# A change to a kernel

A Trainium2 kernel in raw Bass. Each change is traced through the code before it is run; then its result is given, and at the end why.

## The inputs

From the reference program:

~~~python
kernel_name = 'mk_conv_seq_d1_conv_nchw256_r4_248427'
_drawn_inputs = setup_inputs
def setup_inputs(seed: int=0):
    np.random.seed(seed)
    _w = jnp.asarray
    def _rec_inputs():
        import jax
        import jax.numpy as jnp
        _gk = jax.random.key(seed)
        x = 7.22e-05 + 1 * jax.random.normal(jax.random.fold_in(_gk, 1), (8, 64, 16, 16), jnp.float32)
        return x
    x = _rec_inputs()
    def _L0_conv_setup():
        import jax, jax.numpy as jnp
        import numpy as np
        EPS = 1e-05
        GROUPS = 32
        def group_norm(x, w, b):
            B, C, H, W = x.shape
            g = GROUPS
            xr = x.reshape(B, g, C // g, H * W)
            mean = xr.mean(axis=(2, 3), keepdims=True)
            var = xr.var(axis=(2, 3), keepdims=True)
            h = ((xr - mean) / jnp.sqrt(var + EPS)).reshape(B, C, H, W)
            return h * w[None, :, None, None] + b[None, :, None, None]
        key = jax.random.key(seed)
        ks = jax.random.split(key, 7)
        B, C, H, W = (8, 64, 16, 16)
        d = C // 8
        x = jax.random.normal(ks[0], (B, C, H, W), dtype=jnp.float32)
        norm_w = 1.0 + 0.1 * jax.random.normal(ks[1], (C,), dtype=jnp.float32)
        norm_b = 0.1 * jax.random.normal(ks[2], (C,), dtype=jnp.float32)
        s = 1.0 / np.sqrt(C)
        Wq = jax.random.normal(ks[3], (d, C), dtype=jnp.float32) * s
        Wk = jax.random.normal(ks[4], (d, C), dtype=jnp.float32) * s
        Wv = jax.random.normal(ks[5], (C, C), dtype=jnp.float32) * s
        Wproj = jax.random.normal(ks[6], (C, C), dtype=jnp.float32) * s
        gamma = jnp.full((1,), 0.5, dtype=jnp.float32)
        return {'x': x, 'norm_w': norm_w, 'norm_b': norm_b, 'Wq': Wq, 'Wk': Wk, 'Wv': Wv, 'Wproj': Wproj, 'gamma': gamma}
    _L0_conv_all = _L0_conv_setup()
    _L0_conv_in = {k: v for k, v in _L0_conv_all.items() if k in ('norm_w', 'norm_b', 'Wq', 'Wk', 'Wv', 'Wproj', 'gamma')}
    del _L0_conv_all
    return {'x': x, 'L0_conv_norm_w': _L0_conv_in['norm_w'], 'L0_conv_norm_b': _L0_conv_in['norm_b'], 'L0_conv_Wq': _L0_conv_in['Wq'], 'L0_conv_Wk': _L0_conv_in['Wk'], 'L0_conv_Wv': _L0_conv_in['Wv'], 'L0_conv_Wproj': _L0_conv_in['Wproj'], 'L0_conv_gamma': _L0_conv_in['gamma']}
def setup_inputs(seed=0):
    import zlib
    import numpy as np
    out = dict(_drawn_inputs(seed))
    spreads = {}
    factors = {'L0_conv_norm_w': 2.878}
    for name, (base, spread) in spreads.items():
        noise = np.random.default_rng([zlib.crc32(name.encode()), seed]).standard_normal(out[name].shape)
        drawn = base * np.exp(spread * noise) if base else spread * noise
        out[name] = jnp.asarray(drawn.astype(out[name].dtype))
    for name, factor in factors.items():
        out[name] = (out[name] * factor).astype(out[name].dtype)
    return out
~~~

## The kernel

This version passes the check below.

~~~python
from contextlib import ExitStack
import concourse.bass as bass
from concourse import mybir
ALU = mybir.AluOpType
ACT = mybir.ActivationFunctionType
AX_X = mybir.AxisListType.X
F32 = mybir.dt.float32
F32R = mybir.dt.float32r
BF16 = mybir.dt.bfloat16
B, C, HH, WW = 8, 64, 16, 16
N = HH * WW
GROUPS = 32
CPG = C // GROUPS
D = C // 8
EPS = 1e-5
SCALE = float(D) ** -0.5
P = 128
PAIRS = B // 2
QUADS = B // 4
UW = 2 * C
PARTS = 4
ROWS = PARTS * D
NH = N // P
NORM_W, NORM_B, GAMMA, QMASK, KMASK = range(5)
WQ = KMASK + 1
WK = WQ + 2 * ROWS
WV = WK + 2 * ROWS
WPROJ = WV + P
PACK_COLS = WPROJ + P
WARM = (8, 6, 4)
def build_attention(nc, x, pack, out):
    x_pairs = x.rearrange("(j s) c n -> j (s c) n", s=2)
    out_pairs = out.rearrange("(j s) c n -> j (s c) n", s=2)
    with ExitStack() as ctx:
        def sb(name, shape, dt=F32):
            return ctx.enter_context(nc.sbuf_tensor(name, shape, dt))
        def bank(name):
            return ctx.enter_context(nc.psum_tensor(name, [P, 512], F32))
        def sem(name):
            return ctx.enter_context(nc.semaphore(name))
        X = sb("X", [P, PAIRS, N])
        par = sb("par", [P, PACK_COLS])
        zeros = sb("zeros", [P, 512], BF16)
        neg_half_g = sb("neg_half_g", [P, P])
        ident = sb("ident", [P, P])
        ident_r = sb("ident_r", [P, P], F32R)
        neg_ones = sb("neg_ones", [P, P], F32R)
        exponent = sb("exponent", [P, 2])
        warm_exp = sb("warm_exp", [P, 1])
        stats = sb("stats", [P, PAIRS, 6])
        mv = sb("mv", [P, PAIRS, 2])
        dev = sb("dev", [P, PAIRS])
        dev2 = sb("dev2", [P, PAIRS])
        var = sb("var", [P, PAIRS])
        negm_w = sb("negm_w", [P, PAIRS])
        rstd = sb("rstd", [P, PAIRS])
        mul = sb("mul", [P, PAIRS])
        add = sb("add", [P, PAIRS])
        H = sb("H", [P, PAIRS, N])
        WU = sb("WU", [P, P])
        QKhi = sb("QKhi", [P, QUADS, 2 * N], F32R)
        Qs = sb("Qs", [P, QUADS, N], F32R)
        Ks = sb("Ks", [P, QUADS, N], F32R)
        U = sb("U", [P, PAIRS, NH, 2, UW])
        mx = sb("mx", [P, PAIRS, 2, NH])
        MXC = sb("MXC", [P, PAIRS, NH, P], F32R)
        MXT = sb("MXT", [P, PAIRS, N], F32R)
        E = sb("E", [P, B, NH, N])
        rec = sb("rec", [P, PAIRS, NH * 2])
        Z = sb("Z", [P, PAIRS, NH, 2, C])
        Y = sb("Y", [P, PAIRS, N])
        bank_qk = [bank("qk0"), bank("qk1")]
        bank_m = bank("bank_m")
        bank_u = bank("bank_u")
        bank_st = [bank("st0"), bank("st1")]
        bank_s = [bank("s0"), bank("s1")]
        bank_gn = bank_st[1]
        bank_pv = [bank_qk[0], bank_u]
        bank_t = bank_qk[1]
        x_in = [sem(f"x_in{j}") for j in range(PAIRS)]
        par_in = sem("par_in")
        zeros_set, mxc_zeroed, neg_g_set, ident_set = sem("zeros_set"), sem("mxc_zeroed"), sem("neg_g_set"), sem("ident_set")
        exponent_set, identr_set = sem("exponent_set"), sem("identr_set")
        ones_set, pool_chain = sem("ones_set"), sem("pool_chain")
        stats_done, mv_done, group_stats = sem("stats_done"), sem("mv_done"), sem("group_stats")
        dev_done, dev2_done, var_done, negm_w_done = sem("dev_done"), sem("dev2_done"), sem("var_done"), sem("negm_w_done")
        rstd_done, mul_done, add_done = sem("rstd_done"), sem("mul_done"), sem("add_done")
        h_dve, h_act = sem("h_dve"), sem("h_act")
        wu_ready, wu_kept = sem("wu_ready"), sem("wu_kept")
        qk_ready, qk_high, qk_stacked = sem("qk_ready"), sem("qk_high"), sem("qk_stacked")
        u_ready, u_kept = sem("u_ready"), sem("u_kept")
        s_ready, max_done, max_high, max_cols = sem("s_ready"), sem("max_done"), sem("max_high"), sem("max_cols")
        max_turned, max_rows = sem("max_turned"), sem("max_rows")
        st_ready, exp_done = sem("st_ready"), sem("exp_done")
        pv_ready, rec_done, z_done, turned = sem("pv_ready"), sem("rec_done"), sem("z_done"), sem("turned")
        y_done, y_out = sem("y_done"), sem("y_out")
        block = ctx.enter_context(nc.Block())
        @block.sync
        def _(sp):
            for j in (0, 2, 3):
                sp.dma_start(X[:, j, :], x_pairs[j]).then_inc(x_in[j], 16)
            for j in range(PAIRS):
                sp.wait_ge(y_done, j + 1)
                sp.dma_start(out_pairs[j], Y[:, j, :]).then_inc(y_out, 16)
            sp.wait_ge(y_out, 16 * PAIRS)
        @block.gpsimd
        def _(pool):
            nc.gpsimd.memset(ident[:], 0.0).then_inc(pool_chain, 1)
            nc.gpsimd.memset(neg_half_g[:], -1.0 / CPG).then_inc(pool_chain, 1)
            pool.wait_ge(pool_chain, 1)
            nc.gpsimd.affine_select(out=ident[:], in_=ident[:], compare_op=ALU.not_equal, fill=1.0, base=0,
                                    pattern=[[-1, P]], channel_multiplier=1).then_inc(ident_set, 1)
            blocks = neg_half_g[:].rearrange("p (g c) -> p g c", c=CPG)
            pool.wait_ge(pool_chain, 2)
            nc.gpsimd.affine_select(out=blocks, in_=blocks, compare_op=ALU.is_ge, fill=0.0, base=0,
                                    pattern=[[-CPG, P // CPG], [0, CPG]], channel_multiplier=1).then_inc(pool_chain, 1)
            pool.wait_ge(pool_chain, 3)
            nc.gpsimd.affine_select(out=blocks, in_=blocks, compare_op=ALU.is_ge, fill=0.0, base=CPG - 1,
                                    pattern=[[CPG, P // CPG], [0, CPG]], channel_multiplier=-1).then_inc(neg_g_set, 1)
            nc.gpsimd.memset(exponent[:], -0.5).then_inc(exponent_set, 1)
            nc.gpsimd.memset(neg_ones[:].bitcast(F32), -1.0).then_inc(ones_set, 1)
            nc.gpsimd.memset(MXC[:].rearrange("p j h c -> p (j h c)").bitcast(F32), 0.0).then_inc(mxc_zeroed, 1)
            nc.gpsimd.memset(U[:].rearrange("p j h s c -> p (j h s) c")[:, :, C:UW], 1.0).then_inc(ones_set, 1)
            pool.wait_ge(exponent_set, 1)
            for q in range(QUADS):
                two = slice(2 * q, 2 * q + 2)
                pool.wait_ge(var_done, q + 1)
                nc.gpsimd.tensor_tensor(rstd[:, two], var[:, two], exponent[:], ALU.pow).then_inc(rstd_done, 1)
        @block.scalar
        def _(act):
            act.dma_start(X[:, 1, :], x_pairs[1]).then_inc(x_in[1], 16)
            act.dma_start(par[:], pack).then_inc(par_in, 16)
            act.wait_ge(zeros_set, 1)
            nc.scalar.activation(warm_exp[:], zeros[:, 0:1], ACT.Exp)
            def keep_high(q):
                act.wait_ge(qk_ready, q + 1)
                for t in range(2):
                    cols = slice(t * N, (t + 1) * N)
                    nc.scalar.copy(QKhi[:, q, cols], bank_qk[q][:, cols]).then_inc(qk_high, 1)
            def norm_odd(q):
                j = 2 * q + 1
                act.wait_ge(add_done, 2 * (q + 1))
                act.wait_ge(x_in[j], 16)
                nc.scalar.activation(H[:, j, :], X[:, j, :], ACT.Identity, bias=add[:, j:j + 1],
                                     scale=mul[:, j:j + 1]).then_inc(h_act, 1)
            def keep_u(q):
                act.wait_ge(u_ready, q + 1)
                nc.scalar.copy(U[:, 2 * q:2 * q + 2, :, :, 0:C].rearrange("p j h s c -> p (j h s) c"),
                               bank_u[:].rearrange("p (g c) -> p g c", c=C)).then_inc(u_kept, 1)
            def keep_max_rows(p):
                act.wait_ge(max_turned, p + 1)
                half = (p % 2) * N
                nc.scalar.copy(MXT[:, p, :], bank_m[:, half:half + N]).then_inc(max_rows, 1)
            def exps(b):
                act.wait_ge(st_ready, b + 1)
                nc.scalar.activation(E[:, b, :, :].rearrange("p h n -> p (h n)"), bank_st[b % 2][:], ACT.Exp,
                                     scale=SCALE).then_inc(exp_done, 1)
            def keep_wu():
                act.wait_ge(wu_ready, 1)
                nc.scalar.activation(WU[:], bank_m[:, 0:P], ACT.Copy,
                                     scale=par[:, GAMMA:GAMMA + 1]).then_inc(wu_kept, 1)
            act.wait_ge(ident_set, 1)
            nc.scalar.copy(ident_r[:], ident[:]).then_inc(identr_set, 1)
            norm_odd(0)
            keep_wu()
            norm_odd(1)
            keep_high(0)
            keep_u(0)
            keep_high(1)
            keep_u(1)
            for p in range(PAIRS):
                keep_max_rows(p)
                exps(2 * p)
                exps(2 * p + 1)
        @block.vector
        def _(dve):
            nc.vector.memset(zeros[:], 0.0).then_inc(zeros_set, 1)
            def channel_stats(q):
                for j in (2 * q, 2 * q + 1):
                    dve.wait_ge(x_in[j], 16)
                    nc.vector.bn_stats(stats[:, j, :], X[:, j, :]).then_inc(stats_done, 1)
                for j in (2 * q, 2 * q + 1):
                    dve.wait_ge(stats_done, j + 1)
                    nc.vector.bn_aggr(mv[:, j, :], stats[:, j, :]).then_inc(mv_done, 1)
            def group_var(q):
                two = slice(2 * q, 2 * q + 2)
                dve.wait_ge(group_stats, q + 1)
                neg = bank_gn[:, 4 * q:4 * q + 4].rearrange("p (j t) -> p t j", t=2)
                nc.vector.tensor_tensor(dev[:, two], neg[:, 0, :], mv[:, two, 0], ALU.add).then_inc(dev_done, 1)
                dve.wait_ge(dev_done, q + 1)
                nc.vector.tensor_tensor(dev2[:, two], dev[:, two], dev[:, two], ALU.mult).then_inc(dev2_done, 1)
                dve.wait_ge(dev2_done, q + 1)
                nc.vector.scalar_tensor_tensor(out=var[:, two], in0=dev2[:, two], scalar=EPS, in1=neg[:, 1, :],
                                               op0=ALU.add, op1=ALU.subtract).then_inc(var_done, 1)
                if q == 0:
                    dve.wait_ge(par_in, 16)
                nc.vector.tensor_scalar(negm_w[:, two], neg[:, 0, :], par[:, NORM_W:NORM_W + 1], None,
                                        ALU.mult).then_inc(negm_w_done, 1)
            def affine(q):
                j = 2 * q
                dve.wait_ge(rstd_done, q + 1)
                nc.vector.tensor_scalar(mul[:, j:j + 2], rstd[:, j:j + 2], par[:, NORM_W:NORM_W + 1], None,
                                        ALU.mult).then_inc(mul_done, 1)
                dve.wait_ge(negm_w_done, q + 1)
                for i in range(2):
                    nc.vector.tensor_scalar(add[:, j + i:j + i + 1], negm_w[:, j + i:j + i + 1],
                                            rstd[:, j + i:j + i + 1], par[:, NORM_B:NORM_B + 1], ALU.mult,
                                            ALU.add).then_inc(add_done, 1)
                dve.wait_ge(mul_done, q + 1)
                dve.wait_ge(add_done, 2 * q + 1)
                nc.vector.tensor_scalar(H[:, j, :], X[:, j, :], mul[:, j:j + 1], add[:, j:j + 1], ALU.mult,
                                        ALU.add).then_inc(h_dve, 1)
            def stack(q):
                for t, (dst, mask) in enumerate(((Qs, QMASK), (Ks, KMASK))):
                    dve.wait_ge(qk_high, 2 * q + 2)
                    cols = slice(t * N, (t + 1) * N)
                    nc.vector.scalar_tensor_tensor(out=dst[:, q, :], in0=QKhi[:, q, cols].bitcast(F32),
                                                   scalar=par[:, mask:mask + 1], in1=bank_qk[q][:, cols],
                                                   op0=ALU.mult, op1=ALU.add).then_inc(qk_stacked, 1)
            def row_max(b):
                dve.wait_ge(s_ready, b + 1)
                nc.vector.tensor_reduce(mx[:, b // 2, b % 2, :], bank_s[b % 2][:].rearrange("p (h m) -> p h m", h=NH),
                                        AX_X, ALU.max).then_inc(max_done, 1)
            def split_max(p):
                r = 2 * ROWS * (p % 2)
                high = MXC[:, p, :, r:r + ROWS + 1:ROWS].rearrange("p h s -> p s h")
                low = MXC[:, p, :, r + 1:r + ROWS + 2:ROWS].rearrange("p h s -> p s h")
                if p == 0:
                    dve.wait_ge(mxc_zeroed, 1)
                dve.wait_ge(max_done, 2 * p + 2)
                nc.vector.tensor_copy(high, mx[:, p, :, :]).then_inc(max_high, 1)
                dve.wait_ge(max_high, p + 1)
                nc.vector.tensor_tensor(low, mx[:, p, :, :], high.bitcast(F32), ALU.subtract).then_inc(max_cols, 1)
            def normalize(p):
                dve.wait_ge(pv_ready, p + 1)
                pv = bank_pv[p % 2][:].rearrange("p (g c) -> p g c", c=P)
                nc.vector.reciprocal(rec[:, p, :].unsqueeze(2), pv[:, :, C:C + 1]).then_inc(rec_done, 1)
                dve.wait_ge(rec_done, p + 1)
                nc.vector.tensor_tensor(Z[:, p, :, :, :].rearrange("p h s c -> p (h s) c"), pv[:, :, 0:C],
                                        rec[:, p, :].unsqueeze(2).to_broadcast([P, NH * 2, C]),
                                        ALU.mult).then_inc(z_done, 1)
            def residual(p):
                dve.wait_ge(turned, p + 1)
                half = (p % 2) * N
                nc.vector.tensor_tensor(Y[:, p, :], bank_t[:, half:half + N], X[:, p, :], ALU.add).then_inc(y_done, 1)
            channel_stats(0)
            group_var(0)
            channel_stats(1)
            affine(0)
            group_var(1)
            affine(1)
            stack(0)
            row_max(0)
            row_max(1)
            split_max(0)
            stack(1)
            for p in range(1, PAIRS):
                row_max(2 * p)
                row_max(2 * p + 1)
                split_max(p)
                if p == PAIRS - 1:
                    normalize(0)
            for p in range(PAIRS):
                if p > 0:
                    normalize(p)
                residual(p)
        @block.tensor
        def _(pe):
            pe.wait_ge(zeros_set, 1)
            def keep_warm(n):
                for _ in range(n):
                    nc.tensor.matmul(bank_s[0][:], zeros[:, 0:P], zeros[:], start=True, stop=True)
            def weights_u():
                pe.wait_ge(par_in, 16)
                nc.tensor.matmul(bank_m[:, 0:P], par[:, WV:WV + P], par[:, WPROJ:WPROJ + P], start=True,
                                 stop=True).then_inc(wu_ready, 1)
            def group_stats_of(q):
                if q == 0:
                    pe.wait_ge(neg_g_set, 1)
                pe.wait_ge(mv_done, 2 * q + 2)
                nc.tensor.matmul(bank_gn[:, 4 * q:4 * q + 4], neg_half_g[:],
                                 mv[:, 2 * q:2 * q + 2, :].rearrange("p j t -> p (j t)"), start=True,
                                 stop=True).then_inc(group_stats, 1)
            def project_qk(q):
                if q == 0:
                    pe.wait_ge(par_in, 16)
                pe.wait_ge(h_dve, q + 1)
                pe.wait_ge(h_act, q + 1)
                for t, w in enumerate((WQ, WK)):
                    for i, j in enumerate((2 * q, 2 * q + 1)):
                        mm = nc.tensor.matmul(bank_qk[q][2 * ROWS * i:2 * ROWS * (i + 1), t * N:(t + 1) * N],
                                              par[:, w:w + 2 * ROWS], H[:, j, :], start=True, stop=True)
                mm.then_inc(qk_ready, 1)
            def project_u(q):
                if q == 0:
                    pe.wait_ge(wu_kept, 1)
                else:
                    pe.wait_ge(u_kept, q)
                for i, j in enumerate((2 * q, 2 * q + 1)):
                    for h in range(NH):
                        k = (i * NH + h) * P
                        mm = nc.tensor.matmul(bank_u[:, k:k + P], H[:, j, h * P:(h + 1) * P], WU[:], start=True,
                                              stop=True)
                mm.then_inc(u_ready, 1)
            def scores_by_query(p):
                if p % 2 == 0:
                    pe.wait_ge(qk_stacked, p + 2)
                if p >= 1:
                    pe.wait_ge(max_done, 2 * p)
                for h in range(NH):
                    for b in (2 * p, 2 * p + 1):
                        r = ROWS * (b % 4)
                        mm = nc.tensor.matmul(bank_s[b % 2][:, h * N:(h + 1) * N],
                                              Qs[r:r + ROWS, b // 4, h * P:(h + 1) * P], Ks[r:r + ROWS, b // 4, :],
                                              start=True, stop=True)
                        if h == NH - 1:
                            mm.then_inc(s_ready, 1)
            def turn_max(p):
                if p == 0:
                    pe.wait_ge(identr_set, 1)
                else:
                    pe.wait_ge(max_rows, p)
                pe.wait_ge(max_cols, p + 1)
                half = (p % 2) * N
                for h in range(NH):
                    mm = nc.tensor.matmul(bank_m[:, half + h * P:half + (h + 1) * P], MXC[:, p, h, :], ident_r[:],
                                          start=True, stop=True)
                mm.then_inc(max_turned, 1)
            def scores_by_key(p):
                if p >= 1:
                    pe.wait_ge(exp_done, 2 * p)
                for h in range(NH):
                    for b in (2 * p, 2 * p + 1):
                        r = ROWS * (b % 4)
                        nc.tensor.matmul(bank_st[b % 2][:, h * N:(h + 1) * N], Ks[r:r + ROWS, b // 4, h * P:(h + 1) * P],
                                         Qs[r:r + ROWS, b // 4, :], start=(h == 0), stop=False, skip_group_check=True)
                if p == 0:
                    pe.wait_ge(ones_set, 1)
                pe.wait_ge(max_rows, p + 1)
                for h in range(NH):
                    for b in (2 * p, 2 * p + 1):
                        r = ROWS * (b % 4)
                        mm = nc.tensor.matmul(bank_st[b % 2][:, h * N:(h + 1) * N], neg_ones[r:r + 2, :],
                                              MXT[r:r + 2, p, :], start=False, stop=(h == NH - 1),
                                              skip_group_check=True)
                        if h == NH - 1:
                            mm.then_inc(st_ready, 1)
            def weigh_values(p):
                if p == 0:
                    pe.wait_ge(ones_set, 2)
                if p % 2 == 0:
                    pe.wait_ge(u_kept, p // 2 + 1)
                if p >= 2:
                    pe.wait_ge(z_done, p - 1)
                for s in range(2):
                    b = 2 * p + s
                    pe.wait_ge(exp_done, b + 1)
                    for h in range(NH):
                        k = (2 * h + s) * P
                        for m in range(NH):
                            mm = nc.tensor.matmul(bank_pv[p % 2][:, k:k + UW], E[:, b, m, h * P:(h + 1) * P],
                                                  U[:, p, m, s, :], start=(m == 0), stop=(m == NH - 1))
                mm.then_inc(pv_ready, 1)
            def turn_output(p):
                pe.wait_ge(z_done, p + 1)
                if p >= 1:
                    pe.wait_ge(y_done, p)
                half = (p % 2) * N
                for h in range(NH):
                    mm = nc.tensor.transpose(bank_t[:, half + h * P:half + (h + 1) * P],
                                             Z[:, p, h, :, :].rearrange("p s c -> p (s c)"), ident[:])
                mm.then_inc(turned, 1)
            keep_warm(WARM[0])
            group_stats_of(0)
            weights_u()
            keep_warm(WARM[1])
            group_stats_of(1)
            project_qk(0)
            project_u(0)
            scores_by_query(0)
            project_qk(1)
            project_u(1)
            turn_max(0)
            scores_by_query(1)
            scores_by_key(0)
            turn_max(1)
            scores_by_query(2)
            for p in range(PAIRS):
                if p >= 1:
                    turn_output(p - 1)
                if p + 1 < PAIRS:
                    scores_by_key(p + 1)
                weigh_values(p)
                if p + 3 < PAIRS:
                    scores_by_query(p + 3)
                if p + 2 < PAIRS:
                    turn_max(p + 2)
            turn_output(PAIRS - 1)
def pack_parameters(norm_w, norm_b, Wq, Wk, Wv, Wproj, gamma, np):
    pack = np.zeros((P, PACK_COLS), np.float32)
    part = (np.arange(P) % ROWS) // D
    pack[:, QMASK] = np.where(part >= 2, -1.0, 0.0)
    pack[:, KMASK] = np.where(part % 2 == 1, -1.0, 0.0)
    for s in range(2):
        rows = slice(s * C, (s + 1) * C)
        pack[rows, NORM_W], pack[rows, NORM_B] = norm_w, norm_b
        for part in range(PARTS):
            k = s * ROWS + part * D
            pack[rows, WQ + k:WQ + k + D] = Wq.T
            pack[rows, WK + k:WK + k + D] = Wk.T
        pack[rows, WV + s * C:WV + (s + 1) * C] = Wv
        pack[rows, WPROJ + s * C:WPROJ + (s + 1) * C] = Wproj.T
    pack[:, GAMMA] = gamma[0]
    return pack
def kernel(x, L0_conv_norm_w, L0_conv_norm_b, L0_conv_Wq, L0_conv_Wk, L0_conv_Wv, L0_conv_Wproj, L0_conv_gamma):
    import numpy as np
    import concourse.bacc as bacc
    from concourse.bass_utils import run_bass_kernel_spmd
    x = np.ascontiguousarray(x).reshape(B, C, N)
    pack = pack_parameters(*(np.asarray(v) for v in (L0_conv_norm_w, L0_conv_norm_b, L0_conv_Wq, L0_conv_Wk,
                                                      L0_conv_Wv, L0_conv_Wproj, L0_conv_gamma)), np)
    nc = bacc.Bacc("TRN2", target_bir_lowering=False, num_devices=1)
    arrays = {"x_dram": x, "pack_dram": pack}
    args = [nc.dram_tensor(name, v.shape, F32, kind="ExternalInput").ap() for name, v in arrays.items()]
    out = nc.dram_tensor("out_dram", (B, C, N), F32, kind="ExternalOutput").ap()
    build_attention(nc, *args, out)
    got = run_bass_kernel_spmd(nc, [arrays], core_ids=[0])
    return got.results[0]["out_dram"].reshape(B, C, HH, WW)
~~~

## The check

Each version is built for the chip and then run in the instruction-level simulator with its race detector on. The run must end, and the outputs must be finite and agree with the reference within bounds. A version can fail by a data race, a semaphore race, a deadlock, NaN or inf, wrong values, a read of memory that it has not written, or a refusal by the build. The simulator fills memory that was never written with NaN and refuses most reads of bytes that still belong to an earlier tile.

## Change 1, to the kernel above

~~~diff
--- before.py
+++ after.py
@@ -27,7 +27,7 @@
 WV = WK + 2 * ROWS
 WPROJ = WV + P
 PACK_COLS = WPROJ + P
-WARM = (8, 6, 4)
+WARM = (7, 2, 4, 4)
 def build_attention(nc, x, pack, out):
     x_pairs = x.rearrange("(j s) c n -> j (s c) n", s=2)
     out_pairs = out.rearrange("(j s) c n -> j (s c) n", s=2)
@@ -74,7 +74,7 @@
         bank_u = bank("bank_u")
         bank_st = [bank("st0"), bank("st1")]
         bank_s = [bank("s0"), bank("s1")]
-        bank_gn = bank_st[1]
+        bank_gn = bank_st
         bank_pv = [bank_qk[0], bank_u]
         bank_t = bank_qk[1]
         x_in = [sem(f"x_in{j}") for j in range(PAIRS)]
@@ -97,7 +97,7 @@
         block = ctx.enter_context(nc.Block())
         @block.sync
         def _(sp):
-            for j in (0, 2, 3):
+            for j in (0, 2):
                 sp.dma_start(X[:, j, :], x_pairs[j]).then_inc(x_in[j], 16)
             for j in range(PAIRS):
                 sp.wait_ge(y_done, j + 1)
@@ -128,7 +128,8 @@
                 nc.gpsimd.tensor_tensor(rstd[:, two], var[:, two], exponent[:], ALU.pow).then_inc(rstd_done, 1)
         @block.scalar
         def _(act):
-            act.dma_start(X[:, 1, :], x_pairs[1]).then_inc(x_in[1], 16)
+            for j in (1, 3):
+                act.dma_start(X[:, j, :], x_pairs[j]).then_inc(x_in[j], 16)
             act.dma_start(par[:], pack).then_inc(par_in, 16)
             act.wait_ge(zeros_set, 1)
             nc.scalar.activation(warm_exp[:], zeros[:, 0:1], ACT.Exp)
@@ -185,7 +186,7 @@
             def group_var(q):
                 two = slice(2 * q, 2 * q + 2)
                 dve.wait_ge(group_stats, q + 1)
-                neg = bank_gn[:, 4 * q:4 * q + 4].rearrange("p (j t) -> p t j", t=2)
+                neg = bank_gn[q][:, 0:4].rearrange("p (j t) -> p t j", t=2)
                 nc.vector.tensor_tensor(dev[:, two], neg[:, 0, :], mv[:, two, 0], ALU.add).then_inc(dev_done, 1)
                 dve.wait_ge(dev_done, q + 1)
                 nc.vector.tensor_tensor(dev2[:, two], dev[:, two], dev[:, two], ALU.mult).then_inc(dev2_done, 1)
@@ -244,10 +245,10 @@
                 half = (p % 2) * N
                 nc.vector.tensor_tensor(Y[:, p, :], bank_t[:, half:half + N], X[:, p, :], ALU.add).then_inc(y_done, 1)
             channel_stats(0)
+            channel_stats(1)
             group_var(0)
-            channel_stats(1)
+            group_var(1)
             affine(0)
-            group_var(1)
             affine(1)
             stack(0)
             row_max(0)
@@ -278,7 +279,7 @@
                 if q == 0:
                     pe.wait_ge(neg_g_set, 1)
                 pe.wait_ge(mv_done, 2 * q + 2)
-                nc.tensor.matmul(bank_gn[:, 4 * q:4 * q + 4], neg_half_g[:],
+                nc.tensor.matmul(bank_gn[q][:, 0:4], neg_half_g[:],
                                  mv[:, 2 * q:2 * q + 2, :].rearrange("p j t -> p (j t)"), start=True,
                                  stop=True).then_inc(group_stats, 1)
             def project_qk(q):
@@ -345,22 +346,22 @@
                                               skip_group_check=True)
                         if h == NH - 1:
                             mm.then_inc(st_ready, 1)
-            def weigh_values(p):
+            def weigh_values(p, s):
                 if p == 0:
                     pe.wait_ge(ones_set, 2)
                 if p % 2 == 0:
                     pe.wait_ge(u_kept, p // 2 + 1)
                 if p >= 2:
                     pe.wait_ge(z_done, p - 1)
-                for s in range(2):
-                    b = 2 * p + s
-                    pe.wait_ge(exp_done, b + 1)
-                    for h in range(NH):
-                        k = (2 * h + s) * P
-                        for m in range(NH):
-                            mm = nc.tensor.matmul(bank_pv[p % 2][:, k:k + UW], E[:, b, m, h * P:(h + 1) * P],
-                                                  U[:, p, m, s, :], start=(m == 0), stop=(m == NH - 1))
-                mm.then_inc(pv_ready, 1)
+                b = 2 * p + s
+                pe.wait_ge(exp_done, b + 1)
+                for h in range(NH):
+                    k = (2 * h + s) * P
+                    for m in range(NH):
+                        mm = nc.tensor.matmul(bank_pv[p % 2][:, k:k + UW], E[:, b, m, h * P:(h + 1) * P],
+                                              U[:, p, m, s, :], start=(m == 0), stop=(m == NH - 1))
+                if s == 1:
+                    mm.then_inc(pv_ready, 1)
             def turn_output(p):
                 pe.wait_ge(z_done, p + 1)
                 if p >= 1:
@@ -372,13 +373,15 @@
                 mm.then_inc(turned, 1)
             keep_warm(WARM[0])
             group_stats_of(0)
-            weights_u()
             keep_warm(WARM[1])
             group_stats_of(1)
+            weights_u()
+            keep_warm(WARM[2])
             project_qk(0)
             project_u(0)
+            project_qk(1)
+            keep_warm(WARM[3])
             scores_by_query(0)
-            project_qk(1)
             project_u(1)
             turn_max(0)
             scores_by_query(1)
@@ -386,11 +389,12 @@
             turn_max(1)
             scores_by_query(2)
             for p in range(PAIRS):
+                weigh_values(p, 0)
+                if p + 1 < PAIRS:
+                    scores_by_key(p + 1)
                 if p >= 1:
                     turn_output(p - 1)
-                if p + 1 < PAIRS:
-                    scores_by_key(p + 1)
-                weigh_values(p)
+                weigh_values(p, 1)
                 if p + 3 < PAIRS:
                     scores_by_query(p + 3)
                 if p + 2 < PAIRS:
~~~

### Trace

1. The hunks in order.
- `WARM` becomes `(7, 2, 4, 4)`.
- `bank_gn` becomes the list `bank_st`.
- The load of X pair 3 moves from SP to ACT, between pair 1 and `par`, and still increments `x_in[3]`.
- `group_var(q)` reads `bank_gn[q][:, 0:4]`, and `group_stats_of(q)` writes the same columns.
- The DVE order becomes stats 0, stats 1, var 0, var 1, affine 0, affine 1.
- `weigh_values` takes `s` and increments `pv_ready` only at s == 1.
- The PE prologue puts `weights_u` after both group statistics and `project_qk(1)` plus a warm run before `scores_by_query(0)`.
- The PE loop becomes weigh s=0, keys p+1, turn p-1, weigh s=1.

2. Loads. Does any reader of X[:, 3] rely on the SP queue? `channel_stats(1)` has `dve.wait_ge(x_in[j], 16)` for j=3, and `norm_odd(1)` waits on `x_in[3]` too. Each `x_in[j]` has one DMA, so 16 means that transfer landed. `par_in` likewise has a single DMA. DVE waits on it in `group_var(0)` and PE in `weights_u`. ACT reads `par` only after `wu_ready`, which follows PE's wait. The order of the three ACT transfers does not matter.

3. Group statistics banks. With `bank_gn = bank_st`, q=0 uses st0 and q=1 uses st1. PE may run `group_stats_of(1)` while DVE reads st0 in `group_var(0)`, since `mv_done` now reaches 4 before that read. Would that collide? The Trainium skill's PSUM page makes the hazard one of bank and quadrant; these are two banks. With the old single bank, the reordered DVE code would have had this conflict, so the split matters. The reads of st1 wait for `group_stats` >= 2. Shapes: a [128,128] stationary times [128,4] moving gives [128,4], and the rearrange of 4 columns gives t=2, j=2. `scalar_tensor_tensor` has `dev2` in SBUF and only `neg` in PSUM, so its operands are legal.

4. Reuse of st0 and st1. Who orders the last read of `neg` before `scores_by_key(0)`? The read for `negm_w` increments `negm_w_done`. DVE waits for 1 in `affine(0)` and 2 in `affine(1)`, before the reductions and `split_max(0)`. PE waits `max_cols` >= 1 in `turn_max(0)`, ahead of `scores_by_key(0)`. The other reads of `neg` precede these on strict-FIFO DVE and are closed by `dev_done` and the later chain. Stale written-bits in st0 are cleared by `start=(h == 0)`; h=1 then finds clear bits in columns 256..511 and overwrites. The -1 times max matmuls then accumulate into set bits. That holds for both banks.

5. DVE semaphores by value. `stats_done` goes 1,2 and then 3,4, with `mv_done` 1..4. `group_var(0)` waits `group_stats` 1, `dev_done` 1, `dev2_done` 1; q=1 waits 2 of each. `affine(0)` waits `rstd_done` 1, `negm_w_done` 1 (already 2), `mul_done` 1, `add_done` 1. `affine(1)` waits 2, 2, 2, 3. Could a wait be met by the wrong increment? Each counter has one incrementing engine in one order, so a larger count contains the smaller. Pool waits `var_done` 1 then 2 and writes disjoint `rstd` columns. `norm_odd(0)` waits `add_done` 2; the `mul` write comes ahead of those adds in the FIFO, with no reordering between them.

6. Prologue deadlock check. DVE needs `group_stats` 2 before `affine(0)`. PE supplies it after `mv_done` 4, which needs only X loads and DVE's own work. Then `weights_u` gives `wu_ready`. ACT runs `norm_odd(0)` after `add_done` 2, `keep_wu`, then `norm_odd(1)` after `add_done` 4. PE's `project_qk(0)` needs `h_dve` 1 and `h_act` 1; `project_u(0)` needs `wu_kept` 1; `project_qk(1)` needs 2 and 2. None of these depends on the scores. DVE reaches `stack(0)` after `affine(1)`, ACT gives `qk_high` 2, and PE's `scores_by_query(0)` gets `qk_stacked` 2. `project_u(1)` needs `u_kept` 1, behind `keep_high(0)` and `keep_u(0)`, both already fed. `stack(1)` needs `qk_high` 4, fed by `qk_ready` 2. No cycle appears.

7. Banks in the prologue. `project_qk(1)` writes qk1 while ACT and DVE read qk0: different banks. The fourth `keep_warm` writes s0; its first reader, `row_max(0)`, waits `s_ready` 1, after `scores_by_query(0)` has overwritten all 512 columns. Could warm matmuls overlap the K=32 scores in s0 from another row tile? The warm ones use all 128 rows, and the first scores in s0, those of `scores_by_query(0)`, use row group 0, which lies within them and is not a disjoint tile. All four `WARM` indices exist. `weights_u` writes bank_m; `turn_max(0)` rewrites it only after `wu_kept` was awaited in `project_u(0)`.

8. Loop trip p=0. `weigh_values(0, 0)` waits `ones_set` 2, `u_kept` 1, `exp_done` 1, and writes qk0 columns 0..127 and 256..383. The readers of qk0 ended with `qk_stacked` 2. `scores_by_key(1)` waits `exp_done` 2, freeing both st banks, and `max_rows` 2, from ACT after `max_turned` 2 by `turn_max(1)`. `weigh_values(0, 1)` writes columns 128..255 and 384..511, then `pv_ready` becomes 1. Does its start harm the s=0 results? It clears bits over the bank, not data, and each s=0 pair m=0, m=1 was already complete. Every group is contiguous on PE, so no open sum in qk0 is interrupted. Then `scores_by_query(3)` waits `max_done` 6 and `turn_max(2)` waits `max_cols` 3; DVE reaches both without a PV result.

9. Trip p=1. `weigh_values(1, 0)` writes bank_u. Its old reader `keep_u(1)` precedes the exponentials in ACT's FIFO and `exp_done` 3 is awaited. `scores_by_key(2)` needs `exp_done` 4 and `max_rows` 3, both fed by earlier PE work. `turn_output(0)` needs `z_done` 1. DVE's `normalize(0)` follows `split_max(3)`, which needs `s_ready` 8 from trip 0. It is reachable. The target qk1 was last read by `stack(1)`, closed by `qk_stacked` 4 in `scores_by_query(2)`. While DVE normalizes qk0, PE writes bank_u, st or qk1.

10. Trips p=2 and p=3. At p=2: `z_done` 1 frees qk0, `exp_done` 5, keys(3) waits `exp_done` 6 and `max_rows` 4, and `turn_output(1)` waits `z_done` 2 and `y_done` 1. `normalize(1)` has `pv_ready` 2 and follows `residual(0)` with `turned` 1. At p=3: `z_done` 2 frees bank_u, `exp_done` 7, `turn_output(2)` waits `z_done` 3 and `y_done` 2, then `exp_done` 8 and `pv_ready` 4. The final turn waits `z_done` 4 and `y_done` 3. `pv_ready` totals four, `y_done` four and `y_out` 64, as awaited. Turning between weigh halves touches qk1 only, never the bank of the half-filled PV result.

11. Weighing. Arithmetic is unchanged apart from placement, and no wait lost its increment. The riskiest new access is the matmul of statistics 1 running while DVE reads statistics 0, closed by `bank_gn[q][:, 0:4]` using separate banks. Reuse of st0 is closed by `pe.wait_ge(max_cols, p + 1)`. The forecast is a pass.

Verdict before the run: it passes the check (chance of passing: 95 in 100).

### Result

The version passed the check.

## Why change 1 passed

A near version failed with a data race:

~~~text
PsumBankConflict: PSUM bank conflict (core 0): PE WRITE(st1) and the earlier DVE READ(st1) both use PSUM bank 5, partitions 0-31, and nothing orders them: the earlier instruction is DVE instruction #10 and engine PE is only synchronized with DVE instructions through #9.
Prior Instruction I-155 : DVE TensorTensor wait:S[group_stats]>=1 out=[dt.float32@dev_set:[[4, 128], [1, 2]]] in=[dt.float32@st1_set:[[512, 128], [2, 2]], dt.float32@mv_set:[[8, 128], [2, 2]]] op=AluOpType.add  update:S[dev_done]++1
[cut]
~~~

From that version to this one:

~~~diff
--- before.py
+++ after.py
@@ -75,5 +75,5 @@
         bank_st = [bank("st0"), bank("st1")]
         bank_s = [bank("s0"), bank("s1")]
-        bank_gn = bank_st[1]
+        bank_gn = bank_st
         bank_pv = [bank_qk[0], bank_u]
         bank_t = bank_qk[1]
@@ -187,5 +187,5 @@
                 two = slice(2 * q, 2 * q + 2)
                 dve.wait_ge(group_stats, q + 1)
-                neg = bank_gn[:, 4 * q:4 * q + 4].rearrange("p (j t) -> p t j", t=2)
+                neg = bank_gn[q][:, 0:4].rearrange("p (j t) -> p t j", t=2)
                 nc.vector.tensor_tensor(dev[:, two], neg[:, 0, :], mv[:, two, 0], ALU.add).then_inc(dev_done, 1)
                 dve.wait_ge(dev_done, q + 1)
@@ -280,5 +280,5 @@
                     pe.wait_ge(neg_g_set, 1)
                 pe.wait_ge(mv_done, 2 * q + 2)
-                nc.tensor.matmul(bank_gn[:, 4 * q:4 * q + 4], neg_half_g[:],
+                nc.tensor.matmul(bank_gn[q][:, 0:4], neg_half_g[:],
                                  mv[:, 2 * q:2 * q + 2, :].rearrange("p j t -> p (j t)"), start=True,
                                  stop=True).then_inc(group_stats, 1)
~~~

The tight spot is `group_stats_of(1)` against `group_var(0)`. DVE now runs `channel_stats(1)` before `group_var(0)`, so `mv_done` can reach 4 before DVE reads the first group statistics. PE's wait `pe.wait_ge(mv_done, 2 * q + 2)` then no longer places the second matmul after those reads.

`bank_gn = bank_st`, with `bank_gn[q][:, 0:4]` in the matmul and in `neg`, keeps it right: q=0 uses st0 and q=1 uses st1.

The near version kept both in st1, in columns 0 to 3 and 4 to 7. Its message names a PE write of st1 against DVE instruction #10, the add that waits `group_stats` >= 1 and increments `dev_done`. One memset, four `bn_stats` and four `bn_aggr` make nine DVE instructions, so PE was synchronized exactly through the last `bn_aggr`. The message names only the engine of the write; it is likely the q=1 statistics matmul.

The deciding rule is in the message and on the PSUM page of the Trainium skill: two engines' accesses to one bank and quadrant need an order even at disjoint columns. In the kernel before the change, `group_var(0)` preceded `channel_stats(1)` on DVE, so `mv_done` 4 covered its reads.

The trace in hindsight. The forecast was right. Step 3 decided it: it separated the two banks and foresaw the conflict that the near version's message reports. Step 4 closed the later reuse of st0 and st1 through `max_cols`.

Step 9 is false in one list: "While DVE normalizes qk0, PE writes bank_u, st or qk1". `turn_max(2)` can still be writing bank_m during `normalize(0)`, and qk1 does not belong: `turn_output(0)` waits `z_done` 1 and `turn_output(2)` waits `z_done` 3. None of these is qk0, so the conclusion stands.

The run settles, for the simulator, the deadlock and semaphore doubts of steps 5, 6 and 10. It settles nothing about the chip. No step rested on left-out lines.

To carry over. When work is moved ahead of a PSUM read on the reading engine, recheck whether the semaphore PE awaits still covers that read before PE writes the same bank and quadrant, even at other columns; if it does not, the two results need separate banks or quadrants, or another wait.
